# A change to a kernel

A Trainium2 kernel in raw Bass. Each change is traced through the code before it is run; then its result is given, and at the end why.

## The inputs

From the reference program:

~~~python
kernel_name = 'mk_early_fusion_d2_tok_img256_r4_1a2104'
~~~

The reference program's inputs, by name, type and shape:

~~~text
x: float32 [128, 1, 224, 224]
txt: float32 [128, 32, 64]
L0_tok_W: float32 [7, 64]
L0_tok_b: float32 [64]
L0_attn_ln_w: float32 [64]
L0_attn_ln_b: float32 [64]
L0_attn_Wu: float32 [64, 128]
L0_attn_bu: float32 [128]
L0_attn_Wv: float32 [64, 128]
L0_attn_bv: float32 [128]
L0_attn_Wbase: float32 [64, 128]
L0_attn_bbase: float32 [128]
L0_attn_q_w: float32 [1, 128]
L0_attn_q_b: float32 [1, 128]
L0_attn_k_w: float32 [1, 128]
L0_attn_k_b: float32 [1, 128]
L0_attn_w_rel: float32 [2047]
L0_attn_Wo: float32 [128, 64]
L0_attn_bo: float32 [64]
L0_ffn_hl_w: float32 [4, 16, 64]
L0_ffn_hl_b: float32 [4, 16]
L0_ffn_wq: float32 [4, 4, 16, 16]
L0_ffn_wk: float32 [4, 16, 16]
L0_ffn_wv: float32 [4, 16, 16]
L0_ffn_gate_w: float32 [4, 4, 64]
L0_ffn_gate_b: float32 [4, 4]
L0_ffn_ln_g: float32 [16]
L0_ffn_ln_b: float32 [16]
L0_ffn_fc1_w: float32 [16, 16]
L0_ffn_fc1_b: float32 [16]
L0_ffn_fc2_w: float32 [16, 16]
L0_ffn_fc2_b: float32 [16]
L0_ffn_fnorm_g: float32 [16]
L0_ffn_fnorm_b: float32 [16]
L0_ffn_fgate_w: float32 [4, 64]
L1_attn_Wk: float32 [64, 64]
L1_attn_Wv: float32 [64, 64]
L1_attn_Wr: float32 [64, 64]
L1_attn_Wo: float32 [64, 64]
L1_attn_Wk_ffn: float32 [64, 256]
L1_attn_Wv_ffn: float32 [256, 64]
L1_attn_Wr_ffn: float32 [64, 64]
L1_attn_g1: float32 [64]
L1_attn_b1: float32 [64]
L1_attn_g2: float32 [64]
L1_attn_b2: float32 [64]
L1_attn_spatial_decay: float32 [64]
L1_attn_spatial_first: float32 [64]
L1_ffn_Wr: float32 [64, 64]
L1_ffn_br: float32 [64]
L1_ffn_W1: float32 [64, 64, 128]
L1_ffn_b1: float32 [64, 128]
L1_ffn_W2: float32 [64, 128, 64]
L1_ffn_b2: float32 [64, 64]
~~~

## The kernel

This version passes the check below. Parts that the changes do not touch are left out, as marked.

~~~python
from contextlib import ExitStack
import numpy as np
import concourse.bass as bass
from concourse import mybir
F32 = mybir.dt.float32
BF16 = mybir.dt.bfloat16
U32 = mybir.dt.uint32
ALU = mybir.AluOpType
ACT = mybir.ActivationFunctionType
AX_X = mybir.AxisListType.X
ds = bass.ds
B, IMG, TXT, D = 128, 224, 32, 64
# ... lines 13 to 60 left out
def build(nc, t_in, out):
    ctx = ExitStack()
    with ctx:
# ... lines 64 to 78 left out
        PS = ctx.enter_context(nc.psum_tensor("PS", [P, 8, 512], F32))
# ... lines 80 to 323 left out
        (b_sx, b_sxF, b_vs, b_vx, b_pad, b_k, b_kk, b_q, b_qk, b_s, b_max, b_sub, b_exp, b_pt, b_ptk, b_av, b_avk, b_bt, b_den, b_o, b_om, b_oT, b_oF, b_gate, b_gd, b_ge, b_gs, b_m1, b_pw1, b_r1, b_hn, b_fxT, b_fxF, b_fc1, b_h1, b_fc2, b_y, b_yT, b_pw2, b_r2, b_fo, b_foT, b_foF, b_fg, b_wd, b_we, b_h, b_chain4, b_chain5) = map(sem, (
            "b_sx b_sxF b_vs b_vx b_pad b_k b_kk b_q b_qk b_s b_max b_sub b_exp b_pt b_ptk b_av b_avk b_bt b_den b_o b_om b_oT b_oF b_gate b_gd b_ge b_gs b_m1 b_pw1 b_r1 b_hn b_fxT b_fxF b_fc1 b_h1 b_fc2 b_y b_yT b_pw2 b_r2 b_fo b_foT b_foF b_fg b_wd b_we b_h b_chain4 b_chain5").split())
# ... lines 326 to 396 left out
        def _(pe):
# ... lines 398 to 504 left out
            def b_transpose(g, u):
                pe.wait_ge(ln_xn, NG + g + 1)
                wait(pe, b_vx, g)
                wait(pe, b_pad, g)
                to_features(xn[0:NTOK, u, :], F_).then_inc(ln_xT, 1)
            def b_heads(g, u):
# ... lines 511 to 528 left out
            def b_query(e):
                def stage(g, u):
                    pe.wait_ge(b_kk, g + 1)
                    wait(pe, b_qk, g * NE + e)
                    project(f_wq[:, :, e, :], u, Q_).then_inc(b_q, 1)
                return stage
            def tokens(b):
                return slice(b * NTOK, (b + 1) * NTOK)
            def b_scores(b, p):
                def stage(g, u):
                    k = (g * G + b) * 2 + p
                    if b == 0 and p == 0:
                        pe.wait_ge(b_qk, (g + 1) * NE)
                    for i in range(2):
                        wait(pe, b_sub, 2 * k - 1 + i)
                        pe.matmul(bank(i, NTOK, NE * NTOK), identb[:, :], cmask[:, :, :].rearrange("p e t -> p (e t)"),
                                  start=True, stop=True)
                    for e in range(NE):
                        for i in range(2):
                            rows = slice(32 * (2 * p + i), 32 * (2 * p + i) + DH)
                            mm = pe.matmul(PS[0:NTOK, i, e * NTOK:(e + 1) * NTOK], qF[rows, u, e, tokens(b)],
                                           kF[rows, u, tokens(b)], start=False, stop=True, skip_group_check=True)
                    mm.then_inc(b_s, 1)
                return stage
            def b_turn(b, p):
                def stage(g, u):
                    k = (g * G + b) * 2 + p
                    for i in range(2):
                        pe.wait_ge(b_exp, 2 * k + i + 1)
                        wait(pe, b_ptk, 2 * k - 1 + i)
                        for e in range(NE):
                            t = slice(e * NTOK, (e + 1) * NTOK)
                            mm = pe.transpose(PS[0:NTOK, T0_ + i, t], Pe[:, p, i, t], ident[0:NTOK, 0:NTOK])
                        mm.then_inc(b_pt, 1)
                return stage
            def b_attend(b):
                def stage(g, u):
                    pe.wait_ge(b_ptk, (g * G + b) * 4 + 4)
                    if b == 0:
                        pe.wait_ge(b_vx, g + 1)
                    wait(pe, b_o, g * G + b)
                    for n in range(NH):
                        mm = pe.matmul(PS[32 * n:32 * n + 32, O_, 0:NE * NTOK], Vx[:, u, b * NH + n, :], PT[:, b % 2, n, :],
                                       start=True, stop=True)
                    mm.then_inc(b_av, 1)
                return stage
            def b_back(b):
                def stage(g, u):
                    pe.wait_ge(b_avk, g * G + b + 1)
                    for e in range(NE):
                        mm = pe.transpose(PS[0:NTOK, O_, e * P:(e + 1) * P], OTf[:, b % 2, e * NTOK:(e + 1) * NTOK],
                                          ident[:, :])
                    mm.then_inc(b_bt, 1)
                return stage
            def b_outT(k):
                def stage(g, u):
                    pe.wait_ge(b_om, g * G + 2 * k + 2)
                    if k == 0:
                        pe.wait_ge(b_qk, (min(g + 3, NG) if isinstance(g, int) else g + 3) * NE)
                    else:
                        pe.wait_ge(b_oF, g * 2 + 1)
                    for c in range(4):
                        mm = pe.transpose(PS[:, Q_, c * NTOK:(c + 1) * NTOK],
                                          OT[:, u, 2 * k + c // 2, (c % 2) * P:(c % 2 + 1) * P], ident[0:NTOK, 0:NTOK])
                    mm.then_inc(b_oT, 1)
                return stage
            def b_gates(g, u):
                pe.wait_ge(b_oF, g * 2 + 2)
                pe.matmul(bank(Q_, NTOK, G * NM), ones[:, 0:NTOK], f_gb[:, :, :].rearrange("p b e -> p (b e)"),
                          start=True, stop=True)
                for b in range(G):
                    for h in range(2):
                        mm = pe.matmul(PS[0:NTOK, Q_, b * NM:(b + 1) * NM], OF[:, b * 2 + h, :], f_gw[:, h, :],
                                       start=False, stop=True, skip_group_check=True)
                mm.then_inc(b_gate, 1)
            def b_fx(g, u):
                pe.wait_ge(b_hn, g + 1)
                wait(pe, b_wd, g)
                to_features(hn[:, :], Z_).then_inc(b_fxT, 1)
            def b_fc1s(g, u):
                pe.wait_ge(b_fxF, g + 1)
                pe.matmul(bank(Z_, P, FC), f_fc1[:, 0, :], fxF[:, :], start=True, stop=True).then_inc(b_fc1, 1)
            def b_fc2s(g, u):
                pe.wait_ge(b_h1, g + 1)
                pe.matmul(bank(Z_, P, FC), f_fc2[:, 0, :], h1[:, :], start=True, stop=True).then_inc(b_fc2, 1)
            def b_yTs(g, u):
                pe.wait_ge(b_y, g + 1)
                to_tokens(yF[:, :], Z_).then_inc(b_yT, 1)
            def b_foTs(g, u):
                pe.wait_ge(b_fo, g + 1)
                to_features(fo[:, :], Z_).then_inc(b_foT, 1)
            def b_fgates(g, u):
                pe.wait_ge(b_foF, g + 1)
                for q in range(2):
                    mm = pe.matmul(PS[0:NTOK, Z_, q * 2 * NH:(q + 1) * 2 * NH], foF[:, q * NTOK:(q + 1) * NTOK],
# ... lines 624 to 637 stand in the diff
                pe.wait_ge(ln_xn, 2 * NG + g + 1)
                wait(pe, ln_xF, 2 * NG + g)
                to_features(xn[0:NTOK, u, :], T_).then_inc(ln_xT, 1)
            def flat(w):
                return w[:, :, :].rearrange("p k d -> p (k d)")
            def c_kvr(g, u):
                pe.wait_ge(ln_xF, 2 * NG + g + 1)
                wait(pe, c_kvS, g)
                pe.matmul(PS[:, A_, 0:FC], flat(c_wk), xF[:, u, :], start=True, stop=True)
                pe.matmul(PS[:, A_, FC:2 * FC], flat(c_wv), xF[:, u, :], start=True, stop=True)
                pe.matmul(PS[:, R_, 0:FC], flat(c_wr), xF[:, u, :], start=True, stop=True).then_inc(c_kv, 1)
            def c_out(g, u):
                pe.wait_ge(c_sy, g + 1)
                wait(pe, c_x2, g)
                for q in range(2):
                    mm = pe.matmul(PS[0:NTOK, OO, q * P:(q + 1) * P], sy[:, q * NTOK:(q + 1) * NTOK], flat(c_wo),
                                   start=True, stop=True)
                mm.then_inc(c_wod, 1)
            def c_transpose2(g, u):
                pe.wait_ge(c_xn2, g + 1)
                wait(pe, c_h2F, g)
                to_features(xn2[:, u, :], T2).then_inc(c_xT2, 1)
            def c_mix(g, u):
                pe.wait_ge(c_h2F, g + 1)
                wait(pe, c_krS, g)
                wait(pe, c_h, g)
                for h, bk in enumerate((K0, K1)):
                    for par in range(2):
                        o = PS[:, bk, 0:G * NTOK].rearrange("p (q r t) -> p q r t", q=2, r=2)[:, :, par, :]
                        mm = pe.matmul(o, c_kf[:, par, h * P:(h + 1) * P], h2F[:, :].rearrange("p (q t) -> p q t", q=2),
                                       start=True, stop=True)
                for q in range(2):
                    mm = pe.matmul(PS[0:NTOK, ZZ, q * P:(q + 1) * P], h2F[:, q * NTOK:(q + 1) * NTOK], flat(c_rf),
                                   start=True, stop=True)
                mm.then_inc(c_ff, 1)
            def c_values(g, u):
                pe.wait_ge(c_kkS, g + 1)
                pe.wait_ge(c_r2S, g + 1)
                for b in range(G):
                    for h in range(2):
                        mm = pe.matmul(PS[0:NTOK, ZZ, GC + b * D:GC + (b + 1) * D], kk2[:, h, b * NTOK:(b + 1) * NTOK],
                                       c_vf[:, h, :], start=(h == 0), stop=(h == 1))
                mm.then_inc(c_vfd, 1)
            grouped(pe, NG, (1, c_transpose), (3, c_transpose2), (1, c_kvr), (3, c_mix), (2, c_out), (3, c_values))
            pe.wait_ge(c_h, NG)
            def d_transpose(g, u):
                pe.wait_ge(ln_xn, 3 * NG + g + 1)
                wait(pe, ln_xF, 3 * NG + g)
                to_features(xn[0:NTOK, u, :], 0).then_inc(ln_xT, 1)
            def d_logits(g, u):
                pe.wait_ge(ln_xF, 3 * NG + g + 1)
                wait(pe, d_lgS, g)
                pe.matmul(bank(1, NTOK, G * NX), ones[:, 0:NTOK], d_br[:, :, :].rearrange("p b e -> p (b e)"),
                          start=True, stop=True)
                for q in range(2):
                    mm = pe.matmul(PS[0:NTOK, 1, q * 2 * NX:(q + 1) * 2 * NX], xF[:, u, q * NTOK:(q + 1) * NTOK],
                                   flat(d_wr), start=False, stop=True, skip_group_check=True)
                mm.then_inc(d_lg, 1)
            grouped(pe, NG, (1, d_transpose), (1, d_logits))
            pe.wait_ge(d_oh, 3)
            for b in range(B):
                mm = pe.matmul(PS[0:NX, 2, b:b + 1], OHs[:, b * NX:(b + 1) * NX], d_oneb[:, :], start=True, stop=True)
            mm.then_inc(d_cnt, 1)
            pe.wait_ge(d_nblk, 1)
            pe.matmul(PS[0:NX, 3, 0:1], d_trix[:, :], cs[:, 0:1], start=True, stop=True).then_inc(d_base, 1)
            pe.wait_ge(d_cmp, 1)
            pe.matmul(PS[0:1, 3, 0:NBLK], onesq[0:NX, 0:1], cmp[:, :], start=True, stop=True).then_inc(d_blkp, 1)
            pe.wait_ge(d_off, 1)
            def d_ranks(g, u):
                wait(pe, d_rankS, g - 1)
                pe.matmul(bank(4 + u, NTOK, 512), onesq[0:NX, 0:NTOK], OD[0:NX, ds(g * 512, 512)], start=True, stop=False)
                pe.matmul(bank(4 + u, NTOK, 512), d_trib[:, :], OHs[:, ds(g * 512, 512)], start=False,
                          stop=True).then_inc(d_rank, 1)
            grouped(pe, B // 8, (0, d_ranks))
            pe.wait_ge(e_ones, 2)
            def e_transpose(g, u):
                pe.wait_ge(e_in[u], (g - u) * (4 * (1 + EB)) + 16 * (1 + EB))
                wait(pe, e_xTs, g - 1)
                pe.sem_inc(e_go, 1)
                for k in range(EB):
                    mm = pe.transpose(PS[0:D, u % 2, k * SLOT:(k + 1) * SLOT], xb[:, u, k, :], ident[:, :])
                mm.then_inc(e_xT, 1)
            def e_hidden(g, u):
                pe.wait_ge(e_xTs, g + 1)
                wait(pe, e_h, g - 1)
                for k in range(EB):
                    mm = pe.matmul(PS[:, 2 + u % 2, k * SLOT:(k + 1) * SLOT], wx[0:D + 1, u, k, 0:NHX],
                                   xT[:, u % 2, k * SLOT:(k + 1) * SLOT], start=True, stop=True)
                mm.then_inc(e_up, 1)
            def e_output(g, u):
                pe.wait_ge(e_h, g + 1)
                wait(pe, e_y, g - 1)
                for k in range(EB):
                    o = PS[:, 4 + u % 2, k * D:(k + 1) * D]
                    pe.matmul(o, hT[:, u % 2, k * SLOT:(k + 1) * SLOT], wx[:, u, k, NHX:NHX + D], start=True, stop=False)
                    mm = pe.matmul(o, onesq[96:97, :], wx[96:97, u, k, 0:D], start=False, stop=True)
                mm.then_inc(e_down, 1)
            grouped(pe, NBLK // EB, (0, e_transpose), (2, e_output), (1, e_hidden), unroll=4)
        @block.scalar
        def _(act):
            act.wait_ge(weights_in, 16 * len(loads))
            def keep_rows(g, u):
                act.wait_ge(rows_done, g + 1)
                for c in range(2):
                    o = Y1[:, c, :, ds(g * (G * GRID), G * GRID)].rearrange("p r (n i) -> p r n i", i=GRID)
                    i_ = PS[0:RB, u, c * G * 32:(c + 1) * G * 32].rearrange("p (n r i) -> p r n i", n=G, r=4)
                    a = act.activation(o, i_, ACT.Identity)
                a.then_inc(rows_kept, 1)
            grouped(act, NG, (0, keep_rows))
            for h in range(2):
                act.wait_ge(cols_done, h + 1)
                act.activation(FT[:, 512 * h:512 * h + 512], bank(2 + h, P, 512), ACT.Identity).then_inc(cols_kept, 1)
            for j in range(GRID):
                act.wait_ge(tok_done, j + 1)
                o = tokF[:, :].rearrange("p (b i j) -> p b i j", i=GRID, j=GRID)[:, :, :, j]
                act.activation(o, PS[:, 6 + j % 2, :].rearrange("p (b i) -> p b i", i=GRID), ACT.Identity,
                               bias=tokb[:, :]).then_inc(tok_kept, 1)
            for k in range(B // 8):
                act.wait_ge(tokT_done, k + 1)
                act.activation(H[0:64, k * 512:(k + 1) * 512], bank(k % 2, 64, 512), ACT.Identity).then_inc(tokT_kept, 1)
            T_, B_, S_, U_, V_ = range(5)
            def a_features(g, u):
                act.wait_ge(ln_xT, g + 1)
                wait(act, a_proj, (g - 1) * 4)
                act.activation(xF[:, u, :], bank(T_, P, FC), ACT.Identity, bias=a_lnb[:, :],
                               scale=a_lnw[:, :]).then_inc(ln_xF, 1)
            def a_silus(g, u):
                wait(act, a_rope, g - 1)
                wait(act, a_uo, g - 1)
                for k, (bk, dst, bias) in enumerate(((B_, Bs, a_bb), (S_, Bw, a_bs), (U_, U, a_bu))):
                    act.wait_ge(a_proj, g * 4 + k + 1)
                    act.activation(dst[:, u, :], bank(bk, P, G * NTOK), ACT.Silu, bias=bias[:, :]).then_inc(a_silu, 1)
                act.wait_ge(a_proj, g * 4 + 4)
                act.activation(V[0:NTOK, u, :], bank(V_, NTOK, 512), ACT.Silu).then_inc(a_silu, 1)
            grouped(act, NG, (1, a_features), (1, a_silus))
            act.wait_ge(a_h, NG)
            T0_, O_, F_, Q_, Z_ = 2, 4, 5, 6, 7
            def copy_out(dst, src, **kw):
                return act.activation(dst, src, ACT.Identity, **kw)
            def b_features(g, u):
                act.wait_ge(ln_xT, NG + g + 1)
                copy_out(xF[:, u, :], bank(F_, P, FC)).then_inc(ln_xF, 1)
            def b_headF(g, u):
                act.wait_ge(b_sx, g + 1)
                copy_out(sxF[:, u, :], bank(F_, P, FC), bias=f_hlb[:, :]).then_inc(b_sxF, 1)
            def b_valuesV(g, u):
                act.wait_ge(b_vs, g + 1)
                act.wait_ge(b_pad, g + 1)
                wait(act, b_av, (g - 1) * G)
                copy_out(Vx[:, u, :, 0:DH], bank(F_, NTOK, GC).rearrange("p (n d) -> p n d", d=DH)).then_inc(b_vx, 1)
            def b_keysK(g, u):
                act.wait_ge(b_k, g + 1)
                wait(act, b_s, (g - 1) * 2 * G)
                act.activation(kF[:, u, :], bank(Q_, P, G * NTOK), ACT.Identity,
                               scale=float(DH) ** 0.5).then_inc(b_kk, 1)
            def b_queryQ(e):
                def stage(g, u):
                    act.wait_ge(b_q, g * NE + (e + 1))
                    wait(act, b_s, (g - 1) * 2 * G)
                    copy_out(qF[:, u, e, :], bank(Q_, P, G * NTOK)).then_inc(b_qk, 1)
                return stage
            def b_probs(b, p):
                def stage(g, u):
                    k = (g * G + b) * 2 + p
                    for i in range(2):
                        act.wait_ge(b_sub, 2 * k + i + 1)
                        act.activation(Pe[:, p, i, :], Pe[:, p, i, :], ACT.Exp).then_inc(b_exp, 1)
                return stage
            def b_turned(b, p):
                def stage(g, u):
                    wait(act, b_av, g * G + b - 1)
                    for i in range(2):
                        act.wait_ge(b_pt, ((g * G + b) * 2 + p) * 2 + i + 1)
                        copy_out(PT[:, b % 2, 2 * p + i, :], bank(T0_ + i, NTOK, NE * NTOK)).then_inc(b_ptk, 1)
                return stage
            def b_attendF(b):
                def stage(g, u):
                    act.wait_ge(b_av, g * G + b + 1)
                    wait(act, b_bt, g * G + b - 1)
                    copy_out(OTf[:, b % 2, :], bank(O_, P, NE * NTOK)).then_inc(b_avk, 1)
                return stage
            def b_outF(k):
                def stage(g, u):
                    wait(act, b_gate, g)
                    act.wait_ge(b_oT, g * 2 + k + 1)
                    copy_out(OF[:, 4 * k:4 * k + 4, :], bank(Q_, P, 4 * NTOK)
                             .rearrange("p (c t) -> p c t", c=4)).then_inc(b_oF, 1)
                return stage
            def b_gexp(g, u):
                act.wait_ge(b_gd, g + 1)
                act.activation(ge[:, :], gd[:, :], ACT.Exp).then_inc(b_ge, 1)
            def b_fxFs(g, u):
                act.wait_ge(b_fxT, g + 1)
                wait(act, b_y, g)
                copy_out(fxF[:, :], bank(Z_, P, FC)).then_inc(b_fxF, 1)
            def b_foFs(g, u):
                act.wait_ge(b_foT, g + 1)
                wait(act, b_fg, g)
                copy_out(foF[:, :], bank(Z_, P, FC)).then_inc(b_foF, 1)
            def b_wexp(g, u):
                act.wait_ge(b_wd, g + 1)
                act.activation(ge[:, 0:G * NH], gd[:, 0:G * NH], ACT.Exp).then_inc(b_we, 1)
            grouped(act, NG,
                    (1, b_features), (3, b_turned(3, 1)), (2, b_probs(0, 0)), (3, b_attendF(2)), (4, b_outF(0)),
# ... lines 842 to 851 stand in the diff
            def c_features(g, u):
                act.wait_ge(ln_xT, 2 * NG + g + 1)
                wait(act, c_kv, g - 1)
                act.activation(xF[:, u, :], bank(T_, P, FC), ACT.Identity, bias=c_b1[:, :], scale=c_g1[:, :]).then_inc(ln_xF, 1)
            def c_kvs(g, u):
                act.wait_ge(c_kv, g + 1)
                wait(act, c_sy, g - 1)
                copy_out(kS[:, u, :], PS[:, A_, 0:FC])
                copy_out(ukS[:, u, :], PS[:, A_, 0:FC], bias=c_u[:, :])
                copy_out(vS[:, u, :], PS[:, A_, FC:2 * FC])
                act.activation(rS[:, u, :], PS[:, R_, 0:FC], ACT.Tanh, scale=0.5).then_inc(c_kvS, 1)
            def c_exps(g, u):
                act.wait_ge(c_arg, g + 1)
                wait(act, c_sy, g)
                act.activation(ex[:, :, :], arg[:, :, :], ACT.Exp).then_inc(c_exp, 1)
            def c_features2(g, u):
                act.wait_ge(c_xT2, g + 1)
                wait(act, c_ff, g)
                act.activation(h2F[:, :], bank(T2, P, FC), ACT.Identity, bias=c_b2[:, :], scale=c_g2[:, :]).then_inc(c_h2F, 1)
            def c_relu2(g, u):
                act.wait_ge(c_ff, g + 1)
                wait(act, c_vfd, g)
                wait(act, c_h, g)
                act.activation(kr[:, :, :], PS[:, K0:K1 + 1, 0:G * NTOK], ACT.Relu).then_inc(c_krS, 1)
                act.activation(r2S[:, :], PS[0:NTOK, ZZ, 0:GC], ACT.Tanh, scale=0.5).then_inc(c_r2S, 1)
                act.wait_ge(c_krS, g + 1)
                act.activation(kk2[:, :, :], kr[:, :, :], ACT.Square).then_inc(c_kkS, 1)
            grouped(act, NG, (1, c_features), (3, c_features2), (1, c_kvs), (3, c_relu2), (2, c_exps))
            act.wait_ge(c_h, NG)
            def d_features(g, u):
                act.wait_ge(ln_xT, 3 * NG + g + 1)
                wait(act, d_lg, g - 1)
                copy_out(xF[:, u, :], bank(0, P, FC)).then_inc(ln_xF, 1)
            def d_logitsS(g, u):
                act.wait_ge(d_lg, g + 1)
                wait(act, d_i8, (g - 1) * G)
                copy_out(Lg[:, u, :, :], bank(1, NTOK, G * NX).rearrange("p (b e) -> p b e", b=G)).then_inc(d_lgS, 1)
            grouped(act, NG, (1, d_features), (1, d_logitsS))
            act.wait_ge(d_diff, 1)
            act.activation(TV[:, 1, :], TV[:, 1, :], ACT.Exp).then_inc(d_exp, 1)
            def e_rows(g, u):
                act.wait_ge(e_xT, g + 1)
                wait(act, e_up, g - 1)
                copy_out(xT[0:D, u % 2, :], bank(u % 2, D, EB * SLOT)).then_inc(e_xTs, 1)
            def e_out(g, u):
                act.wait_ge(e_down, g + 1)
                wait(act, e_st[u % 2], (g - u % 2) * 8)
                copy_out(yb[:, u % 2, :, :], bank(4 + u % 2, P, EB * D).rearrange("p (k d) -> p k d", k=EB)).then_inc(e_y, 1)
            grouped(act, NBLK // EB, (0, e_rows), (2, e_out), unroll=4)
        @block.gpsimd
        def _(pool):
            for tile in zeroed:
                pool.memset(tile[:], 0.0).then_inc(zeros_set, 1)
            pool.memset(zt[:, :], 0.0).then_inc(zeros_set, 1)
            pool.memset(onesq[:, :], 1.0).then_inc(const_set, 1)
            pool.memset(d_oneb[:, :], 1.0).then_inc(const_set, 1)
            pool.memset(ones[:, :], 1.0).then_inc(const_set, 1)
            pool.memset(mhalf[:, :], -0.5).then_inc(const_set, 1)
            pool.memset(Vx[:, :, :, :].rearrange("p a b c -> p (a b c)"), 0.0).then_inc(const_set, 1)
            pool.memset(cmask[:, :, :].rearrange("p a b -> p (a b)"), 0.0).then_inc(const_set, 1)
            pool.memset(identb[:, :], 1.0).then_inc(const_set, 1)
            pool.wait_ge(const_set, 7)
            pool.memset(Vx[:, :, :, DH:DH + 1].rearrange("p a b c -> p (a b) c"), 1.0).then_inc(const_set, 1)
            pool.affine_select(out=cmask[:, :, :], in_=cmask[:, :, :], compare_op=ALU.is_ge, fill=-1e30, base=0,
                               pattern=[[0, NE], [-1, NTOK]], channel_multiplier=1).then_inc(mask_set, 1)
            pool.affine_select(out=identb[:, :], in_=identb[:, :], compare_op=ALU.is_equal, fill=0.0, base=0,
                               pattern=[[-1, NTOK]], channel_multiplier=1).then_inc(mask_set, 1)
            pool.wait_ge(rope_set, 1)
            def a_power(g, u):
                pool.wait_ge(ln_var, g + 1)
                wait(pool, ln_xn, g - 1)
                pool.tensor_tensor(rstd[0:NTOK, u, 0:G], stat[0:NTOK, u, 2, 0:G], mhalf[0:NTOK, 0:G],
                                   ALU.pow).then_inc(ln_rstd, 1)
            def a_kparts(g, u):
# ... lines 926 to 938 left out
            def b_pads(b):
                def stage(g, u):
                    pool.wait_ge(b_o, g * G + b + 1)
                    pool.wait_ge(b_pad, g + 1)
# ... lines 943 to 997 left out
        def _(dve):
# ... lines 999 to 1085 left out
            def b_padmask(g, u):
# ... lines 1087 to 1092 left out
                dve.tensor_scalar(padm[:, u, :], PS[0:NTOK, F_, GC:2 * GC], 0.0, None,
                                  ALU.not_equal).then_inc(b_pad, 1)
            def b_maxima(b, p):
                def stage(g, u):
                    k = (g * G + b) * 2 + p
                    dve.wait_ge(b_s, k + 1)
                    wait(dve, b_pt, 2 * k - 2)
                    for i in range(2):
                        dve.tensor_reduce(negmax[:, p, i, :], bank(i, NTOK, NE * NTOK)
                                          .rearrange("p (e t) -> p e t", e=NE), AX_X, ALU.max, negate=True).then_inc(b_max, 1)
                    for i in range(2):
                        dve.wait_ge(b_max, 2 * k + i + 1)
                        dve.tensor_tensor(Pe[:, p, i, :].rearrange("p (e t) -> p e t", e=NE),
                                          bank(i, NTOK, NE * NTOK).rearrange("p (e t) -> p e t", e=NE),
                                          negmax[:, p, i, :].unsqueeze(2).broadcast_to([NTOK, NE, NTOK]), ALU.add).then_inc(b_sub, 1)
                return stage
            def b_outs(b):
                def stage(g, u):
                    o = bank(O_, NTOK, 512).rearrange("p (e n j) -> p e n j", e=NE, n=NH)
                    den = oden[:, :].rearrange("p (e n) -> p e n", e=NE)
                    dve.wait_ge(b_bt, g * G + b + 1)
                    dve.reciprocal(den, o[:, :, :, DH]).then_inc(b_den, 1)
                    dve.wait_ge(b_den, g * G + b + 1)
                    if b == 0:
                        wait(dve, b_m1, g - 1)
                    dve.tensor_tensor(OT[:, u, b, :].rearrange("p (n e d) -> p e n d", n=NH, e=NE), o[:, :, :, 0:DH],
                                      den.unsqueeze(3).broadcast_to([NTOK, NE, NH, DH]), ALU.mult).then_inc(b_o, 1)
                return stage
# ... lines 1121 to 1127 left out
                z = groups_of(bank(Q_, NTOK, G * NM), NS)
                link = Link(dve, b_chain4, g, 12, 0)
                link(dve.tensor_reduce(gst[:, 0, :], z, AX_X, ALU.max))
                dve.tensor_tensor(groups_of(gd[:, :], NS), z, wide(gst[:, 0, :], NS, NE), ALU.subtract).then_inc(b_gd, 1)
            def b_gate2(g, u):
                dve.wait_ge(b_ge, g + 1)
                wait(dve, b_m1, g)
                link = Link(dve, b_chain4, g, 12, 1)
                link(dve.tensor_reduce(gst[:, 1, :], groups_of(ge[:, :], NS), AX_X, ALU.add))
                link(dve.reciprocal(gst[:, 2, :], gst[:, 1, :]))
                dve.tensor_tensor(groups_of(gs[:, :], NS), groups_of(ge[:, :], NS), wide(gst[:, 2, :], NS, NE),
                                  ALU.mult).then_inc(b_gs, 1)
            def head_ln_sums(src, link):
                link(dve.tensor_reduce(hst[:, 0, :], src, AX_X, ALU.add))
                link(dve.tensor_scalar(hst[:, 1, :], hst[:, 0, :], -1.0 / DH, None, ALU.mult))
                link(dve.tensor_tensor(groups_of(hc[:, :], NS), src, wide(hst[:, 1, :], NS, DH), ALU.add))
                link(dve.tensor_tensor(hs[:, :], hc[:, :], hc[:, :], ALU.mult))
                link(dve.tensor_reduce(hst[:, 0, :], groups_of(hs[:, :], NS), AX_X, ALU.add))
                return dve.tensor_scalar(hst[:, 2, :], hst[:, 0, :], 1.0 / DH, EPS8, ALU.mult, ALU.add)
            def head_ln_end(dst, gain, shift, link):
                def row(w):
                    return w[:, :].unsqueeze(1).broadcast_to([NTOK, NS, DH])
                link(dve.tensor_tensor(groups_of(hs[:, :], NS), groups_of(hc[:, :], NS), wide(hst[:, 3, :], NS, DH), ALU.mult))
                link(dve.tensor_tensor(groups_of(hs[:, :], NS), groups_of(hs[:, :], NS), row(gain), ALU.mult))
                return dve.tensor_tensor(groups_of(dst, NS), groups_of(hs[:, :], NS), row(shift), ALU.add)
            def b_mix(g, u):
                dve.wait_ge(b_m1, g + 1)
                link = Link(dve, b_chain4, g, 12, 3)
                m = M1[:, :].rearrange("p (s e d) -> p s d e", s=NS, e=NE)
                link(dve.tensor_reduce(groups_of(hm[:, :], NS), m, AX_X, ALU.add))
                link(dve.tensor_tensor(hm[:, :].rearrange("p (b d) -> p b d", b=G), hm[:, :].rearrange("p (b d) -> p b d", b=G),
                                       resid[:, :].unsqueeze(1).broadcast_to([NTOK, G, D]), ALU.add))
                head_ln_sums(groups_of(hm[:, :], NS), link).then_inc(b_pw1, 1)
            def b_hns(g, u):
                dve.wait_ge(b_r1, g + 1)
                link = Link(dve, b_chain4, g, 12, 10)
                head_ln_end(hn[:, :], f_aff[0], f_aff[1], link).then_inc(b_hn, 1)
            def b_h1s(g, u):
                dve.wait_ge(b_fc1, g + 1)
                dve.tensor_scalar(pmF[:, :], fxF[:, :], 0.0, None, ALU.not_equal)
                link = Link(dve, b_chain5, g, 15, 0)
                link(dve.tensor_scalar(h1[:, :], bank(Z_, P, FC), f_b1[:, 0:1], 0.0, ALU.add, ALU.max))
                dve.tensor_tensor(h1[:, :], h1[:, :], pmF[:, :], ALU.mult).then_inc(b_h1, 1)
            def b_ys(g, u):
                dve.wait_ge(b_fc2, g + 1)
                link = Link(dve, b_chain5, g, 15, 1)
                link(dve.scalar_tensor_tensor(yF[:, :], bank(Z_, P, FC), f_b2[:, 0:1], pmF[:, :], ALU.add, ALU.mult))
                dve.tensor_tensor(yF[:, :], yF[:, :], fxF[:, :], ALU.add).then_inc(b_y, 1)
            def b_ln2(g, u):
                dve.wait_ge(b_yT, g + 1)
                link = Link(dve, b_chain5, g, 15, 2)
                head_ln_sums(groups_of(bank(Z_, NTOK, GC), NS), link).then_inc(b_pw2, 1)
            def b_fos(g, u):
                dve.wait_ge(b_r2, g + 1)
                link = Link(dve, b_chain5, g, 15, 7)
                head_ln_end(fo[:, :], f_aff[2], f_aff[3], link).then_inc(b_fo, 1)
            def b_w1(g, u):
                dve.wait_ge(b_fg, g + 1)
                z = groups_of(bank(Z_, NTOK, NS), G)
                link = Link(dve, b_chain5, g, 15, 9)
                link(dve.tensor_reduce(gst[:, 0, 0:G], z, AX_X, ALU.max))
                link(dve.tensor_tensor(groups_of(gd[:, 0:NS], G), z, wide(gst[:, 0, 0:G], G, NH), ALU.subtract))
                dve.sem_inc(b_wd, 1)
            def b_w2(g, u):
                dve.wait_ge(b_we, g + 1)
                link = Link(dve, b_chain5, g, 15, 11)
                link(dve.tensor_reduce(gst[:, 1, 0:G], groups_of(ge[:, 0:NS], G), AX_X, ALU.add))
                link(dve.reciprocal(gst[:, 2, 0:G], gst[:, 1, 0:G]))
                link(dve.tensor_tensor(groups_of(gst[:, 3, :], G), groups_of(ge[:, 0:NS], G),
                                       wide(gst[:, 2, 0:G], G, NH), ALU.mult))
                link(dve.tensor_tensor(groups_of(hs[:, :], NS), groups_of(fo[:, :], NS), wide(gst[:, 3, :], NS, DH), ALU.mult))
                dve.tensor_tensor(hgroup(g), hgroup(g), hs[:, :], ALU.add).then_inc(b_h, 1)
            grouped(dve, NG,
                    (2, b_maxima(0, 0)), (5, b_h1s), (0, b_ln),
# ... lines 1202 to 1209 stand in the diff
            T_, A_, R_, OO, T2, K0, K1, ZZ = range(8)
            link = Link(dve, c_tab, 0, 5)
            first = c_start[:, :].rearrange("p (q t) -> p q t", q=2)[:, :, 0]
            link(dve.memset(c_start[:, :], 0.0))
            link(dve.memset(first, -1e38))
            link(dve.tensor_scalar(c_w[:, :], c_w[:, :], 1.0 / NTOK, None, ALU.mult))
            link(dve.tensor_scalar(c_u[:, :], c_u[:, :], 1.0 / NTOK, None, ALU.mult))
            dve.memset(Os[:, 0:1], -1e38).then_inc(tab_set, 1)
            dve.memset(Qs[:, 0:1], 0.0).then_inc(tab_set, 1)
            dve.memset(Ns[:, 0:1], 0.0).then_inc(tab_set, 1)
            link(dve.tensor_scalar(c_decay[:, :], c_start[:, :], c_w[:, 0:1], None, ALU.add))
            dve.wait_ge(tab_set, 3)
            def rows_of(t):
                return t.rearrange("p (b d) -> p b d", d=D)
            def c_ln(g, u):
                wait(dve, ln_rstd, 2 * NG + g - 1)
                ln_sums(dve, g, u, 2)
                s_ = stat[0:NTOK, u, 0, 0:G]
                dve.tensor_scalar(stat[0:NTOK, u, 2, 0:G], s_, 1.0 / D, EPS5, ALU.mult, ALU.add)
                dve.tensor_scalar(stat[0:NTOK, u, 2, G:2 * G], s_, (1 + EPS5) / D, EPS5 * EPS5,
                                  ALU.mult, ALU.add).then_inc(ln_var, 1)
            def c_norm(g, u):
                dve.wait_ge(ln_rstd, 2 * NG + g + 1)
                wait(dve, ln_xT, 2 * NG + g - 1)
                for dst, k, done in ((xn[0:NTOK, u, :], G, ln_xn), (X1[:, u, :], 0, c_x1)):
                    dve.tensor_tensor(rows_of(dst), rows_of(xc[0:NTOK, u, :]),
                                      rstd[0:NTOK, u, k:k + G].unsqueeze(2).broadcast_to([NTOK, G, D]),
                                      ALU.mult).then_inc(done, 1)
            def c_wkv1(g, u):
                dve.wait_ge(c_kvS, g + 1)
                wait(dve, c_exp, g)
                link = Link(dve, c_chain, g, C_LINKS, 0)
                k, uk = kS[:, u, :], ukS[:, u, :]
                link(dve.tensor_tensor_scan(Os[:, 1:FC + 1], c_decay[:, :], k, -1e38, ALU.add, ALU.max))
                link(dve.tensor_tensor(Oq[:, :], Os[:, 0:FC], c_start[:, :], ALU.add))
                dve.tensor_tensor(arg[:, 3, :], k, Os[:, 1:FC + 1], ALU.subtract)
                dve.scalar_tensor_tensor(arg[:, 2, :], Oq[:, :], c_w[:, 0:1], Os[:, 1:FC + 1], ALU.add, ALU.subtract)
                link(dve.tensor_tensor(no[:, :], Oq[:, :], uk, ALU.max))
                dve.tensor_tensor(arg[:, 0, :], Oq[:, :], no[:, :], ALU.subtract)
                dve.tensor_tensor(arg[:, 1, :], uk, no[:, :], ALU.subtract).then_inc(c_arg, 1)
            def c_wkv2(g, u):
                dve.wait_ge(c_exp, g + 1)
                wait(dve, c_wod, g)
                v = vS[:, u, :]
                link = Link(dve, c_chain, g, C_LINKS, 3)
                dve.tensor_tensor_scan(Qs[:, 1:FC + 1], ex[:, 2, :], ex[:, 3, :], 0.0, ALU.mult, ALU.add)
                link(dve.tensor_tensor(w1[:, :], ex[:, 3, :], v, ALU.mult))
                dve.tensor_tensor(w2[:, :], ex[:, 0, :], Qs[:, 0:FC], ALU.mult)
                link(dve.tensor_tensor_scan(Ns[:, 1:FC + 1], ex[:, 2, :], w1[:, :], 0.0, ALU.mult, ALU.add))
                dve.tensor_tensor(w3[:, :], ex[:, 1, :], v, ALU.mult)
                link(dve.tensor_tensor(w2[:, :], w2[:, :], ex[:, 1, :], ALU.add))
                link(dve.tensor_tensor(w4[:, :], ex[:, 0, :], Ns[:, 0:FC], ALU.mult))
                link(dve.reciprocal(w1[:, :], w2[:, :]))
                dve.tensor_tensor(w3[:, :], w3[:, :], w4[:, :], ALU.add)
                link(dve.scalar_tensor_tensor(w2[:, :], rS[:, u, :], 1.0, w1[:, :], ALU.add, ALU.mult))
                dve.tensor_tensor(sy[:, :], w3[:, :], w2[:, :], ALU.mult).then_inc(c_sy, 1)
            def c_resid(g, u):
                dve.wait_ge(c_wod, g + 1)
                dve.wait_ge(c_x1, g + 1)
                dve.scalar_tensor_tensor(X2[:, u, :], PS[0:NTOK, OO, 0:GC], 0.5, X1[:, u, :], ALU.mult,
                                         ALU.add).then_inc(c_x2, 1)
                dve.wait_ge(c_x2, g + 1)
                wait(dve, c_rstd2, g - 1)
                s_, m_ = hst2[:, u, 0:G], hst2[:, u, G:2 * G]
                v, c3 = rows_of(X2[:, u, :]), rows_of(hc2[:, u, :])
                link = Link(dve, c_chain, g, C_LINKS, 9)
                link(dve.tensor_reduce(s_, v, AX_X, ALU.add))
                link(dve.tensor_scalar(m_, s_, -1.0 / D, None, ALU.mult))
                link(dve.tensor_tensor(c3, v, m_.unsqueeze(2).broadcast_to([NTOK, G, D]), ALU.add))
                link(dve.tensor_tensor(fT[:, :], hc2[:, u, :], hc2[:, u, :], ALU.mult))
                link(dve.tensor_reduce(s_, rows_of(fT[:, :]), AX_X, ALU.add))
                dve.tensor_scalar(s_, s_, 1.0 / D, EPS5, ALU.mult, ALU.add).then_inc(c_var2, 1)
            def c_norm2(g, u):
                dve.wait_ge(c_rstd2, g + 1)
# ... lines 1284 to 1431 left out
~~~

## The check

Each version is built for the chip and then run in the instruction-level simulator with its race detector on. The run must end, and the outputs must be finite and agree with the reference within bounds. A version can fail by a data race, a semaphore race, a deadlock, NaN or inf, wrong values, a read of memory that it has not written, or a refusal by the build. The simulator fills memory that was never written with NaN and refuses most reads of bytes that still belong to an earlier tile.

## Change 1, to the kernel above

~~~diff
--- before.py
+++ after.py
@@ -624,14 +624,14 @@
                                    f_fg[:, :, :].rearrange("p k n -> p (k n)"), start=True, stop=True)
                 mm.then_inc(b_fg, 1)
             grouped(pe, NG,
-                    (1, b_transpose), (2, b_scores(0, 0)), (3, b_turn(3, 1)), (3, b_attend(2)), (5, b_fc2s), (4, b_outT(0)),
-                    (2, b_scores(0, 1)), (2, b_turn(0, 0)), (3, b_back(2)), (5, b_yTs), (4, b_outT(1)),
-                    (1, b_heads), (2, b_scores(1, 0)), (2, b_turn(0, 1)), (3, b_attend(3)), (4, b_gates),
+                    (1, b_transpose), (2, b_scores(0, 0)), (3, b_turn(3, 1)), (3, b_attend(2)), (4, b_outT(0)),
+                    (2, b_scores(0, 1)), (2, b_turn(0, 0)), (5, b_fc2s), (3, b_back(2)), (4, b_outT(1)),
+                    (1, b_heads), (2, b_scores(1, 0)), (2, b_turn(0, 1)), (5, b_yTs), (3, b_attend(3)), (4, b_gates),
                     (2, b_scores(1, 1)), (2, b_turn(1, 0)), (3, b_back(3)),
                     (1, b_values), (2, b_scores(2, 0)), (2, b_turn(1, 1)), (2, b_attend(0)), (1, b_keys),
-                    (5, b_foTs), (2, b_scores(2, 1)), (1, b_query(0)), (2, b_turn(2, 0)), (2, b_back(0)),
-                    (5, b_fgates), (1, b_query(1)), (2, b_scores(3, 0)), (2, b_turn(2, 1)), (2, b_attend(1)), (1, b_query(2)),
-                    (4, b_fx), (2, b_scores(3, 1)), (2, b_turn(3, 0)), (1, b_query(3)), (2, b_back(1)), (4, b_fc1s))
+                    (2, b_scores(2, 1)), (1, b_query(0)), (2, b_turn(2, 0)), (5, b_foTs), (2, b_back(0)),
+                    (1, b_query(1)), (2, b_scores(3, 0)), (2, b_turn(2, 1)), (5, b_fgates), (2, b_attend(1)), (1, b_query(2)),
+                    (2, b_scores(3, 1)), (2, b_turn(3, 0)), (4, b_fx), (1, b_query(3)), (2, b_back(1)), (4, b_fc1s))
             pe.wait_ge(b_h, NG)
             T_, A_, R_, OO, T2, K0, K1, ZZ = range(8)
             def c_transpose(g, u):
@@ -842,10 +842,10 @@
                     (2, b_turned(0, 0)), (2, b_probs(0, 1)), (4, b_outF(1)),
                     (1, b_headF), (2, b_turned(0, 1)), (2, b_probs(1, 0)), (3, b_attendF(3)),
                     (2, b_turned(1, 0)), (2, b_probs(1, 1)), (4, b_gexp),
-                    (1, b_valuesV), (2, b_turned(1, 1)), (2, b_probs(2, 0)), (2, b_attendF(0)), (1, b_keysK),
-                    (5, b_foFs), (1, b_queryQ(0)), (2, b_turned(2, 0)), (2, b_probs(2, 1)),
+                    (2, b_turned(1, 1)), (2, b_probs(2, 0)), (2, b_attendF(0)), (1, b_keysK),
+                    (1, b_valuesV), (1, b_queryQ(0)), (2, b_turned(2, 0)), (5, b_foFs), (2, b_probs(2, 1)),
                     (1, b_queryQ(1)), (2, b_turned(2, 1)), (2, b_probs(3, 0)), (2, b_attendF(1)), (1, b_queryQ(2)),
-                    (5, b_wexp), (4, b_fxFs), (2, b_turned(3, 0)), (2, b_probs(3, 1)), (1, b_queryQ(3)))
+                    (2, b_turned(3, 0)), (4, b_fxFs), (5, b_wexp), (2, b_probs(3, 1)), (1, b_queryQ(3)))
             act.wait_ge(b_h, NG)
             act.wait_ge(tab_set, 3)
             T_, A_, R_, OO, T2, K0, K1, ZZ = range(8)
@@ -1202,8 +1202,8 @@
                     (2, b_maxima(0, 1)), (5, b_ys), (3, b_outs(2)),
                     (2, b_maxima(1, 0)), (5, b_ln2),
                     (2, b_maxima(1, 1)), (0, b_norm), (4, b_gate1), (3, b_outs(3)),
-                    (2, b_maxima(2, 0)), (4, b_gate2), (5, b_fos),
-                    (2, b_maxima(2, 1)), (1, b_padmask), (4, b_mix), (2, b_outs(0)),
+                    (2, b_maxima(2, 0)), (1, b_padmask), (4, b_gate2), (5, b_fos),
+                    (2, b_maxima(2, 1)), (4, b_mix), (2, b_outs(0)),
                     (2, b_maxima(3, 0)), (5, b_w1), (4, b_hns),
                     (2, b_maxima(3, 1)), (5, b_w2), (2, b_outs(1)))
             dve.wait_ge(b_h, NG)
~~~

### Trace

1. Hunk by hunk.
- PE list: `b_fc2s`, `b_yTs`, `b_foTs`, `b_fgates` and `b_fx` each move later. Bank Z_ (7); semaphores b_h1, b_fc2, b_y, b_yT, b_fo, b_foT, b_foF, b_fg, b_hn, b_wd, b_fxT.
- ACT list: `b_valuesV` moves from before `b_turned(1, 1)` to after `b_keysK`. `b_foFs` moves past `b_queryQ(0)` and `b_turned(2, 0)`. `b_wexp` and `b_fxFs` swap and follow `b_turned(3, 0)`. Banks F_ and Z_; Vx, foF, fxF, ge.
- DVE list: `b_padmask` moves from after `b_maxima(2, 1)` to after `b_maxima(2, 0)`, ahead of `b_gate2` and `b_fos`. Bank F_, padm, b_pad.
- Lags, semaphore names, shapes and indices are unchanged. No operand is new.

2. Bank Z_ on PE. In trip t, lag 5 is group t-5 and lag 4 is t-4. The order is fc2s, yTs, foTs, fgates (t-5), then fx, fc1s (t-4), as before. Could a write land while the previous result is read? fc2s waits b_h1 ≥ t-4, set after the Z_ read in `b_h1s`. yTs waits b_y, incremented by the add behind the linked Z_ read. foTs waits b_fo, behind b_r2 and b_pw2, hence after the reads of `b_ln2`. fgates waits `b_foF`. fx waits `wait(pe, b_wd, g)`, that is t-4 increments, the last of them after the linked Z_ reads of w1(t-5). fc1s waits b_fxF. Each handover closes by its own wait.

3. First third of a middle trip, t=8 (g=6 at lag 2, g=3 at lag 5). Is there a cycle around fc2s? PE runs scores(0,0), turn(3,1), attend(2), outT(0), scores(0,1), turn(0,0), fc2s(3), back(2). turn(0,0) needs b_exp from probs(0,0), which needs maxima(0,0), the first DVE stage. fc2s needs h1s(3), the second DVE stage; its b_fc1 came at the end of trip 7. DVE then wants scores(0,1), already issued, and for `b_ys` wants fc2s. `b_outs(2)` wants back(2), the stage after fc2s. back(2) wants attendF(2), which ACT runs before turned(0,0). No cycle.

4. yTs sits after turn(0,1), before attend(3). attend(3) waits b_o from outs(2); DVE runs ys before outs(2), so yTs needs nothing later than attend(3) does. turn(0,1) needs probs(0,1), from maxima(0,1), ahead of ys. scores(1,0) needs maxima(0,1) only. ln2 follows maxima(1,0), whose scores precede yTs. Clean.

5. Middle: does `b_padmask` at its new place wait on something issued too late? The printed b_pad reader is a compare of `PS[0:NTOK, F_, GC:2 * GC]`; its waits are left out. The evident data dependence is b_values(7) on PE, which precedes scores(2,0). maxima(2,0) before it already needs scores(2,0), so values is issued. Then gate2 waits b_ge: ACT gexp precedes turned(1,1) and needs gate1, ahead on DVE. fos needs b_r2 from the pool.

6. padm has a slot per u. Padmask(7) reuses the slot of group 5 if u alternates by two; the pads of group 5 must finish. pads(3) of group 5 needs outs(3), lag 3, which still precedes padmask. The hidden wait, if on b_om, therefore rests on Pool. Could Pool hold pads(3) behind the M1 product, which needs b_gs from gate2, now behind padmask? That would be a cycle. The Pool stage order and lines 1087 to 1092 are left out, so this stays open; nothing printed shows it.

7. ACT valuesV behind keysK. Its waits are b_vs ≥ g+1, b_pad ≥ g+1 and `wait(act, b_av, (g - 1) * G)`. For g=7 the last is 24: attends of groups through 5, including attend(3) at lag 3, already issued on PE. b_pad comes after maxima(2,0), which ACT probs(2,0) already required. F_ next gets a write from b_transpose in trip 9, with `wait(pe, b_vx, g)` and `wait(pe, b_pad, g)` at g=8: both reads of group 7 done. DVE reads F_ before b_pad, ACT reads it after b_pad, so the two do not collide; the Trainium skill's PSUM page makes even read against read a collision, and the b_pad wait orders this pair.

8. Does anything between the old and new places need b_vx(7)? attend(0) in trip 8 is group 6 and waits `b_vx, g + 1` = 7, which valuesV of group 6 met in trip 7. keysK waits b_k; b_keys on PE writes Q_, and its waits are left out. Had it waited for b_vx of its own group, ACT would stick. Q_ and F_ are different banks, and no printed line ties them. In trip 9, attend(0) of group 7 needs b_vx 8, met in trip 8. First trip t=1, g=0: the b_av wait has a non-positive target, and values and padmask both run.

9. foTs and foFs. PE: scores(2,1), query(0), turn(2,0), foTs, back(0). query(0) needs keysK. turn(2,0) needs probs(2,0). foTs needs fos, ahead of maxima(2,1) on DVE. ACT: keysK, valuesV, queryQ(0), turned(2,0), foFs, probs(2,1). foFs needs foTs, which sits right after turn(2,0) and depends on no later ACT stage. DVE outs(0) needs back(0), which needs attendF(0), already passed on ACT. query(1) needs queryQ(0), also passed. Closed.

10. fgates follows turn(2,1) and needs foFs, earlier on ACT. turn(2,1) needs probs(2,1), from maxima(2,1). DVE w1 follows maxima(3,0), whose scores precede fgates; attend(1) needs outs(0), before maxima(3,0). w1 then waits fgates and gives b_wd.

11. Tail. PE: scores(3,1), turn(3,0), fx, query(3), back(1), fc1s. scores(3,1) needs maxima(3,0). fx needs w1 and hns, both before maxima(3,1); hns depends on mix through Pool. ACT: turned(3,0), fxFs, wexp, probs(3,1). fxFs needs fx and `wait(act, b_y, g)`: ys(3) ran early in the trip. wexp needs w1, already required by fx. w2 needs b_we and stands after maxima(3,1). queryQ(3) needs query(3). No ring appears.

12. ge, gd and gst. On DVE gate1, gate2, w1, w2 keep their order, and gexp, wexp keep theirs. Does wexp overwrite ge before gate2 has read it? hns on the fx path depends on M1, which depends on b_gs, but hns follows w1; now wexp also stands behind fxFs, whose fx waited on b_hn of t-4, which carries b_gs. gexp of the next trip waits b_gd, issued behind w2. Link bases (chain4 0,1,3,10; chain5 0,1,2,7,9,11) still rise in list order, since padmask uses neither.

13. Fill and drain. In t=4, fx(0) and fc1s(0) run without lag 5; `wait(pe, b_wd, 0)` is void. In the last trip, t=NG+4, only lag 5 stages run, on PE, ACT and DVE these: h1s, fc2s, ys, yTs, ln2, fos, foTs, foFs, fgates, w1, wexp, w2, a plain chain in each list.

14. Weighing. The printed handovers stay guarded, and no cycle arises between PE, ACT and DVE. The riskiest new access is the late F_ read of valuesV, closed by `wait(pe, b_vx, g)` in `b_transpose`. What remains is a possible deadlock through the unseen waits of padmask, keys and Pool. The forecast is a pass.

Verdict before the run: it passes the check (chance of passing: 82 in 100).

### Result

The version passed the check. It also gave the right result on a Trainium2 chip.

## Why change 1 passed

A near version failed with a data race:

~~~text
PsumBankConflict: PSUM bank conflict (core 0): Activation READ(PS) and the earlier DVE READ(PS) both use PSUM bank 5, partitions 0-31, and nothing orders them: the earlier instruction is DVE instruction #578 and engine Activation is only synchronized with DVE instructions through #569.
Prior Instruction I-10067 : DVE TensorScalarPtr out=[dt.float32@arena_set+4224:[[22528, 96], [1, 256]]] in=[dt.float32@PS_set+2816:[[4096, 96], [1, 256]], 0] op0=AluOpType.not_equal reverse0=False op1=AluOpType.bypass reverse1=False apply_transpose=False is_tensor_scalar_addr=False is_scalar_tensor_tensor=False is_tensor_tensor_scan=False negate_second_output=False  update:S[b_pad]++1
[cut]
~~~

From that version to this one:

~~~diff
--- before.py
+++ after.py
@@ -783,4 +783,5 @@
             def b_valuesV(g, u):
                 act.wait_ge(b_vs, g + 1)
+                act.wait_ge(b_pad, g + 1)
                 wait(act, b_av, (g - 1) * G)
                 copy_out(Vx[:, u, :, 0:DH], bank(F_, NTOK, GC).rearrange("p (n d) -> p n d", d=DH)).then_inc(b_vx, 1)
@@ -842,6 +843,6 @@
                     (1, b_headF), (2, b_turned(0, 1)), (2, b_probs(1, 0)), (3, b_attendF(3)),
                     (2, b_turned(1, 0)), (2, b_probs(1, 1)), (4, b_gexp),
-                    (1, b_valuesV), (2, b_turned(1, 1)), (2, b_probs(2, 0)), (2, b_attendF(0)), (1, b_keysK),
-                    (1, b_queryQ(0)), (2, b_turned(2, 0)), (5, b_foFs), (2, b_probs(2, 1)),
+                    (2, b_turned(1, 1)), (2, b_probs(2, 0)), (2, b_attendF(0)), (1, b_keysK),
+                    (1, b_valuesV), (1, b_queryQ(0)), (2, b_turned(2, 0)), (5, b_foFs), (2, b_probs(2, 1)),
                     (1, b_queryQ(1)), (2, b_turned(2, 1)), (2, b_probs(3, 0)), (2, b_attendF(1)), (1, b_queryQ(2)),
                     (2, b_turned(3, 0)), (4, b_fxFs), (5, b_wexp), (2, b_probs(3, 1)), (1, b_queryQ(3)))
@@ -1202,6 +1203,6 @@
                     (2, b_maxima(1, 0)), (5, b_ln2),
                     (2, b_maxima(1, 1)), (0, b_norm), (4, b_gate1), (3, b_outs(3)),
-                    (2, b_maxima(2, 0)), (4, b_gate2), (5, b_fos),
-                    (2, b_maxima(2, 1)), (1, b_padmask), (4, b_mix), (2, b_outs(0)),
+                    (2, b_maxima(2, 0)), (1, b_padmask), (4, b_gate2), (5, b_fos),
+                    (2, b_maxima(2, 1)), (4, b_mix), (2, b_outs(0)),
                     (2, b_maxima(3, 0)), (5, b_w1), (4, b_hns),
                     (2, b_maxima(3, 1)), (5, b_w2), (2, b_outs(1)))
~~~

The tightest place is PSUM bank 5 (`F_`). `b_padmask` on DVE reads `PS[0:NTOK, F_, GC:2 * GC]` and `b_valuesV` on ACT reads `bank(F_, NTOK, GC)`. The columns are disjoint, but the bank and partitions are the same. The message and the PSUM page both count read against read on one bank as a conflict.

The line that keeps the pair apart is `act.wait_ge(b_pad, g + 1)` in `b_valuesV`, since `b_pad` rides on the DVE compare itself. It stands in the kernel before the change too.

The near version lacked that line. Its message names the `ALU.not_equal` instruction that updates `b_pad`, with ACT synchronized only through #569 and the DVE read at #578. The ACT reader is not printed, but is likely `b_valuesV`.

Order in the lists does not replace the wait. `b_probs(2, 0)` covers only `b_maxima(2, 0)`, and `b_padmask` comes after it. The moves put `b_padmask` directly behind `b_maxima(2, 0)` and `b_valuesV` after `b_keysK`, so the wait asks for little beyond what ACT has already waited for, and it closes no ring. The new lists without the wait were not run.

Bank 7 (`Z_`) keeps one handover wait per stage, in the same stage order.

The trace in hindsight. The forecast was right. Step 7 decided it: "the b_pad wait orders this pair" is exactly what the near version's message confirms. Step 14 ranks less well than step 7: it names `wait(pe, b_vx, g)` for the riskiest access, which guards the later write by `b_transpose`, while the near failure was the read pair that `b_pad` orders.

Steps 5, 6 and 8 rested on left-out lines: the waits of `b_padmask`, the Pool order and the waits of `b_keys`. The pass settles their doubts about a deadlock; the hidden lines remain unseen.

To carry over. When stages on ACT and DVE that read one PSUM bank are reordered, look for a semaphore wait tied to the other engine's reading instruction, even for two reads of disjoint columns, and check that this wait's producer is not queued behind something the waiting engine must still supply.
